# A change to a kernel

A Trainium2 kernel in raw Bass. Each change is traced through the code before it is run; then its result is given, and at the end why.

## The inputs

From the reference program:

~~~python
kernel_name = 'mk_adj_preln_d4_adj_r2_1ae990'
~~~

The reference program's inputs, by name, type and shape:

~~~text
x: float32 [1354, 256]
adj: int32 [1354, 1354]
L0_gnn_W: float32 [256, 256]
L1_gnn_W1: float32 [8, 256, 64]
L1_gnn_a1: float32 [8, 128]
L1_gnn_Wo: float32 [512, 256]
L1_gnn_ao: float32 [512]
L1_gnn_lin1_w: float32 [256, 512]
L1_gnn_lin1_b: float32 [512]
L1_gnn_lin2_w: float32 [512, 256]
L1_gnn_lin2_b: float32 [256]
L2_gnn_in_W: float32 [256, 256]
L2_gnn_in_b: float32 [256]
L2_gnn_out_W: float32 [256, 256]
L2_gnn_out_b: float32 [256]
L2_gnn_r_W: float32 [256, 768]
L2_gnn_r_b: float32 [256]
L2_gnn_z_W: float32 [256, 768]
L2_gnn_z_b: float32 [256]
L2_gnn_h_W: float32 [256, 768]
L2_gnn_h_b: float32 [256]
L2_gnn_o1_W: float32 [256, 256]
L2_gnn_o1_b: float32 [256]
L2_gnn_o2_W: float32 [256, 256]
L2_gnn_o2_b: float32 [256]
L3_gnn_W: float32 [256, 256]
L3_gnn_a: float32 [64]
L3_gnn_gamma: float32 [256]
L3_gnn_beta: float32 [256]
~~~

## The kernel

This version passes the check below. Parts that the changes do not touch are left out, as marked.

~~~python
import concourse.bass as bass
from concourse import mybir
from contextlib import ExitStack
F32 = mybir.dt.float32
F32R = mybir.dt.float32r
F16 = mybir.dt.float16
I32 = mybir.dt.int32
ALU = mybir.AluOpType
ACT = mybir.ActivationFunctionType
AX = mybir.AxisListType
RMAX = bass.bass_isa.ReduceOp.max
N, D = 1354, 256
NT = (N + 127) // 128
NP = NT * 128
# ... lines 15 to 17 left out
class Scope:
    def __init__(self, nc, ctx, tag):
        self.nc, self.ctx, self.tag, self.sems = nc, ctx, tag, []
    def sb(self, name, shape, dt):
        return self.ctx.enter_context(self.nc.sbuf_tensor(f"{self.tag}_{name}", shape, dt))
    def ps(self, name, shape, dt):
        return self.ctx.enter_context(self.nc.psum_tensor(f"{self.tag}_{name}", shape, dt))
    def sem(self, name):
        self.sems.append(self.nc.alloc_semaphore(f"{self.tag}_{name}"))
        return self.sems[-1]
# ... lines 28 to 33 left out
class Chain:
    def __init__(self, eng, sem):
        self.eng, self.sem, self.n = eng, sem, 0
    def done(self, ins):
        self.n += 1
        ins.then_inc(self.sem, 1)
# ... lines 40 to 44 left out
def load_graph(nc, g, x_dram, adj_dram):
    with ExitStack() as ctx:
# ... lines 47 to 58 left out
        block = s.block()
# ... lines 60 to 62 left out
        def _(sp):
            for t in range(NT):
                if t >= NS:
                    u = t - NS
                    sp.wait_ge(even_ok if u % 2 == 0 else odd_ok, u // 2 + 1)
                sp.dma_start(stage[0:rows(t), t % NS, :],
                             adj_dram[t * 128:t * 128 + rows(t), :]).then_inc(arrived[t % NS], 16)
# ... lines 70 to 104 left out
        def _(dve):
# ... lines 106 to 112 left out
            dve.tensor_copy(g.AT[:, 0:8, (NT - 1) * 128:NP], tp8[(NT - 1) % 2][:, :, :]).then_inc(out8, 1)
# ... lines 114 to 120 left out
        def _(pe):
# ... lines 122 to 133 left out
            pe.wait_ge(out8, NT)
            pe.wait_ge(out3, NT)
            for c, (a, w) in enumerate(CHV):
# ... lines 137 to 143 stand in the diff
        mv = s.sb("mv", [128, NT, 2], F32)
        eps = s.sb("eps", [128, 1], F32)
        std, rstd, shift = (s.sb(k, [128, NT], F32) for k in ("std", "rstd", "shift"))
        h = s.sb("h", [128, NT, D], F32)
        tp = [s.ps(f"tp{i}", [128, 2, 256], F32) for i in range(3)]
        v, std_ok, scale_ok, h_ok, turned, out = (
# ... lines 150 to 155 stand in the diff
            c.done(dve.memset(eps[:, :], 1e-5))
            for t in range(NT):
                c.done(dve.bn_stats(stats[:, t, :], g.x[:, t, :]))
            c.wait()
            for t in range(NT):
                c.done(dve.bn_aggr(mv[:, t, :], stats[:, t, :]))
# ... lines 162 to 166 left out
            for n, (a, k) in enumerate(pairs):
                dve.wait_ge(turned, n + 1)
                dve.tensor_copy(g.hT[:, :, a * 128:(a + k) * 128], tp[n % 3][:, :, 0:k * 128]).then_inc(out, 1)
        @block.scalar
        def _(act):
            act.wait_ge(v, 1 + 2 * NT)
            act.activation(std[:, :], mv[:, :, 1], ACT.Sqrt, bias=eps[:, 0:1]).then_inc(std_ok, 1)
            act.wait_ge(scale_ok, 1)
            for t in range(NT):
                act.activation(h[:, t, :], g.x[:, t, :], ACT.Relu, bias=shift[:, t:t + 1],
                               scale=rstd[:, t:t + 1]).then_inc(h_ok, 1)
        @block.tensor
        def _(pe):
            for n, (a, k) in enumerate(pairs):
                if n >= 3:
                    pe.wait_ge(out, n - 2)
                pe.wait_ge(h_ok, a + k)
                for q in range(k):
                    for f in range(2):
# ... lines 186 to 195 stand in the diff
            s = Scope(nc, ctx, "cosp")
            squares = s.sb("squares", [128, 2, D], F32)
# ... lines 198 to 215 stand in the diff
                    for k in range(2):
                        mm = pe.matmul(bank[t % 3][:, 0:D], g.hT[:, k, t * 128:(t + 1) * 128], wT[:, k, :],
                                       start=k == 0, stop=k == 1)
                    mm.then_inc(wh_mm, 1)
                pe.wait_ge(least_ok, 1)
                pe.transpose(bank[3][0:1, 0:128], least[:, :], g.ident[:, :])
                pe.transpose(bank[3][0:1, 128:256], nsq[:, NT - 1:NT], g.ident[:, :]).then_inc(least_mm, 1)
            @block.scalar
            def _(act):
                for t in range(NT):
                    act.wait_ge(wh_out, t + 1)
                    if t >= 2:
                        act.wait_ge(nsq_ok, t - 1)
                    act.activation(squares[:, t % 2, :], wh[:, t, 0:D], ACT.Square,
                                   accum_out=nsq[:, t:t + 1]).then_inc(nsq_ok, 1)
            @block.vector
            def _(dve):
                for t in range(NT):
                    dve.wait_ge(wh_mm, t + 1)
                    dve.tensor_copy(wh[:, t, 0:D], bank[t % 3][:, 0:D]).then_inc(wh_out, 1)
                dve.wait_ge(nsq_ok, NT)
                dve.tensor_reduce(least[:, :], nsq[:, 0:NT - 1], axis=AX.X, op=ALU.min).then_inc(least_ok, 1)
                dve.wait_ge(least_mm, 1)
# ... lines 239 to 246 left out
def cosine_long(nc, g, wh, nsq):
    with ExitStack() as ctx:
# ... lines 249 to 256 left out
        ag = [s.ps(f"ag{i}", [128, 512], F32) for i in range(4)]
        norm_ok, inv_ok, unit_ok, turned, hi_ok, lo_ok, cos_mm, exp_ok, mask_ok, pt_ok, agg_mm, rsum_ok, agg_out, diag_ok = (
            s.sem(k) for k in ("norm_ok", "inv_ok", "unit_ok", "turned", "hi_ok", "lo_ok", "cos_mm", "exp_ok",
                               "mask_ok", "pt_ok", "agg_mm", "rsum_ok", "agg_out", "diag_ok"))
        block = s.block()
        @block.sync
        def _(sp):
            sp.sem_inc(norm_ok, 1)
        @block.gpsimd
        def _(pool):
            pool.sem_inc(norm_ok, 1)
# ... lines 268 to 319 left out
        def _(dve):
# ... lines 321 to 348 left out
            for c, (a, w) in enumerate(CH):
                for t in range(NT):
# ... lines 351 to 358 left out
                    for n, (lo, hi, m) in enumerate(pieces):
                        mask = g.AT[:, t, a + lo:a + hi] if m is None else m
                        ins = dve.tensor_tensor(block_[:, lo:hi], block_[:, lo:hi], mask, ALU.mult)
# ... lines 362 to 367 left out
def cosine_short(nc, g, wT, wh):
    with ExitStack() as ctx:
# ... lines 370 to 381 left out
        sp_passed, wh_mm, wh_out, whT_mm, whT_out, sq_ok, nb_mm, norm_ok, nsq_ok = (
            s.sem(k) for k in ("sp_passed", "wh_mm", "wh_out", "whT_mm", "whT_out", "sq_ok", "nb_mm", "norm_ok", "nsq_ok"))
        dot_mm, dot_used, exp_ok, probs_ok, agg_mm, agg_out, v = (
            s.sem(k) for k in ("dot_mm", "dot_used", "exp_ok", "probs_ok", "agg_mm", "agg_out", "v"))
        block = s.block()
        blocks = [(m, c) for m in range(2) for c in range(3)]
        @block.sync
        def _(sp):
            sp.sem_inc(sp_passed, 1)
# ... lines 391 to 454 left out
        def _(pool):
            for m in range(2):
                pool.wait_ge(whT_out, 3 * m + 3)
                pool.tensor_tensor(sqT[:, m, :], whT[:, m, :], whT[:, m, :], ALU.mult).then_inc(sq_ok, 1)
        @block.vector
        def _(dve):
# ... lines 461 to 476 left out
            for t in range(NT):
# ... lines 478 to 483 left out
                for c, (a, w) in enumerate(CH):
                    n = 3 * t + c
                    dve.wait_ge(dot_mm, n + 1)
                    ins = dve.tensor_tensor(sim[:, t % 2, a:a + w], bank[n % 6][:, 0:w], den[:, t % 2, a:a + w],
# ... lines 488 to 492 left out
            for r in range(NT):
                dve.wait_ge(agg_mm, r + 1)
# ... lines 495 to 501 stand in the diff
        b.wa = s.sb("wa", [128, KT, 2 * H], F32)
        b.sd = s.sb("sd", [128, NT, 2 * H], F32)
        b.hj = s.sb("hj", [128, NT, H], F32)
        b.f = s.sb("f", [128, NT, 2, H], F32)
# ... lines 506 to 529 stand in the diff
        dtop = s.sb("dtop", [2 * H, 2, 2 * H], F32)
        topb = s.sb("topb", [128, 4 * H], F32)
# ... lines 532 to 537 left out
        peaks = s.sb("peaks", [128, 2, NT], F32)
        absmax = s.sb("absmax", [128, 2], F32)
# ... lines 540 to 571 stand in the diff
                for k in range(KT):
                    mm = pe.matmul(sb_[c][0:2 * H, 0:wd], wa[:, k, :], inT[:, k, a:a + wd],
                                   start=k == 0, stop=k == KT - 1)
                mm.then_inc(sd_mm, 1)
            for t in range(NT):
                for k in range(KT):
                    mm = pe.matmul(ag[0][:, t * 2 * H:(t + 1) * 2 * H], inT[:, k, t * 128:(t + 1) * 128], wa[:, k, :],
                                   start=k == 0, stop=k == KT - 1)
# ... lines 580 to 592 stand in the diff
            if H > 1:
                act.activation(b.f[:, :, 1, :], dn[:, :, :], ACT.Exp).then_inc(f_ok, 1)
                act.activation(b.ri[:, :, :], sn[:, :, :], ACT.Exp, scale=-0.8).then_inc(f_ok, 1)
            act.wait_ge(dcol_ok, 1)
            for c, (a, wd) in enumerate(CH):
                ps = sb_[c][0:H, 0:wd]
                act.activation(ps, ps, ACT.Relu, bias=dcol[:, 0:1]).then_inc(relu_ok, 1)
                act.wait_ge(relu_ok, c + 1)
                act.activation(rowf[:, a:a + wd], ps, ACT.Exp, scale=-0.8).then_inc(exp_ok, 1)
# ... lines 602 to 617 stand in the diff
                    if n * KT + k >= 2:
                        dve.wait_ge(wa_ok, n * KT + k - 1)
# ... lines 620 to 625 stand in the diff
                c_.done(dve.tensor_reduce(tops[:, 0, c:c + 1], ps, axis=AX.X, op=ALU.max))
                c_.done(dve.tensor_reduce(tops[:, 1, c:c + 1], ps, axis=AX.X, op=ALU.min))
            c_.wait()
            c_.done(dve.tensor_reduce(top[:, 0:1], tops[:, 0, :], axis=AX.X, op=ALU.max))
            c_.step(dve.tensor_reduce(top[:, 1:2], tops[:, 1, :], axis=AX.X, op=ALU.min))
            c_.step(dve.tensor_tensor(top[:, 1:2], top[:, 0:1], top[:, 1:2], ALU.subtract))
            c_.step(dve.tensor_scalar(dtop[:, 0, :], g.ident[0:2 * H, 0:2 * H], top[:, 0:1], None, ALU.mult))
            dve.tensor_scalar(dtop[:, 1, :], g.ident[0:2 * H, 0:2 * H], top[:, 1:2], None,
                              ALU.mult).then_inc(top_ok, 1)
            dve.wait_ge(topb_mm, 1)
            dve.wait_ge(dn_mm, 1)
# ... lines 637 to 639 left out
            if H > 1:
                c_.step(dve.tensor_tensor(sn[:, :, :], b.sd[:, :, 0:H], tb, ALU.add))
                dve.tensor_scalar(sn[:, :, :], sn[:, :, :], 0.0, None, ALU.max).then_inc(dn_ok, 1)
            dve.tensor_tensor(dn[:, :, :], b.sd[:, :, H:2 * H], tb, ALU.subtract).then_inc(dn_ok, 1)
            c_.step(dve.tensor_tensor(dt[:, :], topb[0:H, H:2 * H], g.ident[0:H, 0:H], ALU.mult))
            dve.tensor_reduce(dcol[:, :], dt[:, :], axis=AX.X, op=ALU.add).then_inc(dcol_ok, 1)
            if H == 1:
                dve.wait_ge(f_ok, 2)
                for t in range(NT):
                    dve.wait_ge(wh_mm, t + 1)
                    c_.done(dve.tensor_copy(val[:, t, O:V1], b.f[:, t, 0, :]))
# ... lines 651 to 663 stand in the diff
                dve.scalar_tensor_tensor(out=absmax[:, 0:1], in0=absmax[:, 1:2], scalar=-1.0, in1=absmax[:, 0:1],
                                         op0=ALU.mult, op1=ALU.max).then_inc(max_ok, 1)
                dve.wait_ge(f_ok, 4)
                c_.step(dve.tensor_scalar(b.f[:, :, :, :], b.f[:, :, :, :], SCALE16, None, ALU.mult))
                dve.wait_ge(max_mm, 1)
                c_.step(dve.tensor_reduce(whmax[:, 0:1], ag[0][0:1, 0:128], axis=AX.X, op=ALU.max))
# ... lines 670 to 678 left out
            dve.wait_ge(hi_ok, 1)
            c_.step(dve.tensor_tensor(b.row[1][:, :], rowf[:, :], b.row[0][:, :].bitcast(F32), ALU.subtract))
def hold(eng, sem, value, passed):
    eng.wait_ge(sem, value)
    eng.sem_inc(passed, 1)
def head_pairs(eng, H, body):
    with eng.Fori(0, H // 2 - 1) as pair:
        body(pair * 2, 0, 2)
# ... lines 687 to 693 stand in the diff
              for k in (min(G, (c[0] + c[1]) // 128 - a),)]
    NG, NB = len(groups), 4
    in_chunk = [[n for n, (a, k) in enumerate(groups) if c[0] <= a * 128 < c[0] + c[1]] for c in CH]
    val, hj = b.val, b.hj
# ... lines 698 to 709 stand in the diff
            s.sem(k) for k in ("sel_ok", "vf_ok", "vhi_ok", "vlo_ok", "vneg_ok", "s_mm", "row_ok", "neg_ok", "agg_mm",
                               "agg_out", "sum_ok", "val_ok", "passed"))
        block = s.block()
        @block.sync
        def _(sp):
            sp.sem_inc(passed, 1)
        @block.tensor
        def _(pe):
            def rows(h, e, c):
# ... lines 719 to 723 left out
                pe.matmul(sb_[c][:, 0:wd], sel[e][:, :], b.row[1][:, a:a + wd], start=False, stop=True).then_inc(s_mm, 1)
# ... lines 725 to 789 left out
        def _(act):
# ... lines 791 to 806 left out
            def head(h, e, follow):
                act.wait_ge(val_ok, h + 1)
                for c in range(3):
                    if follow:
                        rows(h + 1, c)
                    for n in in_chunk[c]:
                        a, k = groups[n]
                        act.wait_ge(agg_mm, NG * h + n + 1)
                        act.activation(parts[e][:, a:a + k, :, :],
                                       ag[n % NB][:, 0:k * 4 * V1].rearrange("p (i q o) -> p i q o", q=4, o=V1),
                                       ACT.Copy).then_inc(agg_out, 1)
# ... lines 818 to 834 left out
def gat_one_head(nc, g, tag, O, b):
    V1 = O + 1
    NB = 4
    with ExitStack() as ctx:
        s = Scope(nc, ctx, tag)
        sel = s.sb("sel", [1, 128], F32R)
        row = s.sb("row", [128, 3, 512], F32)
        pt = [s.sb(f"pt{c}", [128, NT, CH[c][1]], F32) for c in range(3)]
        sb_ = [s.ps(f"sb{i}", [128, 512], F32) for i in range(3)]
        ag = [s.ps(f"ag{i}", [128, 512], F32) for i in range(NB)]
        sel_ok, s_mm, row_ok, pt_ok, agg_mm, agg_out, sp_passed = (
            s.sem(k) for k in ("sel_ok", "s_mm", "row_ok", "pt_ok", "agg_mm", "agg_out", "sp_passed"))
        block = s.block()
        @block.sync
        def _(sp):
            sp.sem_inc(sp_passed, 1)
        @block.gpsimd
        def _(pool):
            pool.tensor_copy(sel[:, :], g.ones[0:1, :]).then_inc(sel_ok, 1)
        @block.tensor
        def _(pe):
            pe.wait_ge(sel_ok, 1)
            for c, (a, wd) in enumerate(CH):
                pe.matmul(sb_[c][:, 0:wd], sel[:, :], b.row[0][:, a:a + wd], start=True, stop=False)
                pe.matmul(sb_[c][:, 0:wd], sel[:, :], b.row[1][:, a:a + wd], start=False, stop=True).then_inc(s_mm, 1)
# ... lines 860 to 870 left out
        def _(act):
            for c, (a, wd) in enumerate(CH):
                act.wait_ge(s_mm, c + 1)
                act.activation(row[:, c, 0:wd], sb_[c][:, 0:wd], ACT.Copy).then_inc(row_ok, 1)
            for r in range(NT):
                act.wait_ge(agg_mm, r + 1)
                act.activation(g.sums1[:, r, :], ag[r % NB][:, 0:V1], ACT.Copy).then_inc(agg_out, 1)
        @block.vector
        def _(dve):
            for c, (a, wd) in enumerate(CH):
                dve.wait_ge(row_ok, c + 1)
                for t in range(NT):
# ... lines 883 to 894 stand in the diff
        e = s.sb("e", [128, NP], F32)
        bias = s.sb("bias", [128, NP], F32)
        p = s.sb("p", [128, NP], F32)
# ... lines 898 to 910 stand in the diff
            pool.wait_ge(copied, 1)
            pool.wait_ge(val_ok, NT)
            pool.sem_inc(a_ok, 1)
            with pool.Fori(0, H) as h:
                pool.wait_ge(a_ok, NT * h + 1)
                pool.sem_inc(passed, 1)
                pool.tensor_copy(wab[:, :, :], b.wa[:, :, bass.ds(h + H, 1)].broadcast_to([128, KT, 128])).then_inc(copied, 1)
# ... lines 918 to 924 stand in the diff
                for k in range(KT):
                    mm = pe.matmul(bank[t % 2][:, 0:HO], inT[:, k, t * 128:(t + 1) * 128], w[:, k, :],
                                   start=k == 0, stop=k == KT - 1)
                mm.then_inc(wh_mm, 1)
            with pe.Fori(0, H) as h:
                pe.wait_ge(copied, 2 * h + 3)
                for c, (a, wd) in enumerate(CH):
# ... lines 932 to 934 left out
                    mm.then_inc(d_mm, 1)
                for r in range(NT):
                    pe.wait_ge(pn_ok, NT * h + r + 1)
# ... lines 938 to 940 left out
                    mm.then_inc(t_mm, 1)
                    pe.wait_ge(t_ok, 3 * (NT * h + r) + 3)
                    for t in range(NT):
                        mm = pe.matmul(bank[0][:, 0:V1], pT[:, t, :], vh[:, t, :], start=t == 0, stop=t == NT - 1)
                    mm.then_inc(a_mm, 1)
        @block.scalar
        def _(act):
            with act.Fori(0, H) as h:
                for r in range(NT):
                    act.wait_ge(sc_ok, NT * h + r + 1)
                    act.activation(p[:, 0:N], e[:, 0:N], ACT.Exp, bias=neg[:, 0:1],
                                   accum_out=total[:, 0:1]).then_inc(p_ok, 1)
                    act.wait_ge(a_mm, NT * h + r + 1)
                    act.sem_inc(passed, 1)
                    dst = val[:, r, bass.ds(h * V1, V1)] if H > 1 else g.sums1[:, r, :]
                    act.activation(dst, bank[0][:, 0:V1], ACT.Copy).then_inc(a_ok, 1)
        @block.vector
        def _(dve):
# ... lines 959 to 967 left out
            with dve.Fori(0, H) as h:
                for c, (a, wd) in enumerate(CH):
                    dve.wait_ge(d_mm, 3 * h + c + 1)
                    dve.tensor_copy(drow[:, a:a + wd], bank[2 + c][:, 0:wd]).then_inc(d_ok, 1)
                dve.wait_ge(d_ok, 3 * h + 3)
                for r in range(NT):
                    base = first + S * (NT * h + r)
                    dve.wait_ge(a_ok, NT * h + r + 1)
# ... lines 976 to 983 left out
                    dve.tensor_reduce(neg[:, :], e[:, 0:N], axis=AX.X, op=ALU.max).then_inc(v, 1)
                    dve.wait_ge(v, base + 5)
                    dve.tensor_scalar(neg[:, :], neg[:, :], -1.0, None, ALU.mult).then_inc(sc_ok, 1)
                    dve.wait_ge(p_ok, NT * h + r + 1)
                    dve.reciprocal(inv[:, :], total[:, :]).then_inc(v, 1)
                    dve.wait_ge(v, base + 6)
                    dve.tensor_scalar(p[:, 0:N], p[:, 0:N], inv[:, 0:1], None, ALU.mult).then_inc(pn_ok, 1)
                    dve.wait_ge(t_mm, NT * h + r + 1)
                    for q in range(3):
# ... lines 993 to 999 stand in the diff
        s = Scope(nc, ctx, tag)
        inv = s.sb("inv", [128, NT, H], F32)
        xn, e, y = (s.sb(k, [128, 2, HO], F32) for k in ("xn", "e", "y"))
# ... lines 1003 to 1008 stand in the diff
            r4 = raw[:, :, :].rearrange("p t (h o) -> p t h o", o=V1)
            c.step(dve.reciprocal(inv[:, :, :], r4[:, :, :, O]))
            def finish(t):
                b = t % 2
                dve.wait_ge(exp_ok, t + 1)
# ... lines 1014 to 1016 left out
                dve.scalar_tensor_tensor(out=y[:, b, :], in0=xn[:, b, :], scalar=0.0, in1=e[:, b, :],
                                         op0=ALU.max, op1=ALU.add).then_inc(y_ok, 1)
            for t in range(NT):
                b = t % 2
                if t >= 2:
                    dve.wait_ge(y_ok, t - 1)
# ... lines 1023 to 1029 left out
        def _(act):
            for t in range(NT + 1):
                if t < NT:
                    act.wait_ge(neg_ok, t + 1)
                    act.activation(e[:, t % 2, :], e[:, t % 2, :], ACT.Exp).then_inc(exp_ok, 1)
                if t >= 1:
                    act.wait_ge(turned, t)
                    act.activation(outT[:, :, (t - 1) * 128:t * 128], tp[(t - 1) % 3][:, :, :],
                                   ACT.Copy).then_inc(out, 1)
        @block.tensor
        def _(pe):
            for t in range(NT):
                pe.wait_ge(y_ok, t + 1)
                if t >= 3:
                    pe.wait_ge(out, t - 2)
# ... lines 1045 to 1062 stand in the diff
            diff = s.sb("diff", [128, NT, N], F16)
            most = s.sb("most", [128, 4], F32)
            v, most_ok, all_ok = s.sem("v"), s.sem("most_ok"), s.sem("all_ok")
            @block.gpsimd
# ... lines 1067 to 1081 stand in the diff
                    pe.wait_ge(z_ok, n - 3)
                for k in range(2):
                    mm = pe.matmul(bank[n % 4][:, 0:w], w1[:, k, m * 128:(m + 1) * 128], inT[:, k, a:a + w],
                                   start=k == 0, stop=k == 1)
                mm.then_inc(z_mm, 1)
            for t in range(NT):
                pe.wait_ge(z_ok, F * (t // 4 + 1))
                if t >= 4:
                    pe.wait_ge(y_ok, t - 3)
                for k in range(F):
                    pe.matmul(bank[4 + t % 4][:, 0:D], z[:, k, t * 128:(t + 1) * 128], w2[:, k, :],
                              start=k == 0, stop=False)
# ... lines 1094 to 1100 stand in the diff
                act.activation(z[:, m, a:a + w], bank[n % 4][:, 0:w], func, bias=b1[:, m:m + 1]).then_inc(z_ok, 1)
        @block.vector
        def _(dve):
            if check_symmetry:
                c = Chain(dve, v)
                c.step(dve.tensor_tensor(diff[:, :, :], g.A[:, :, 0:N], g.AT[:, :, 0:N], ALU.subtract))
                dve.tensor_reduce(most[:, 0:1], diff[:, :, :], axis=AX.XY, op=ALU.max).then_inc(most_ok, 1)
                dve.wait_ge(all_ok, 1)
                c.step(dve.tensor_scalar(g.symmetric[:, :], most[0:1, 1:2], 0.0, None, ALU.is_le))
            for t in range(NT):
                dve.wait_ge(y_mm, t + 1)
                dve.tensor_tensor(g.x[:, t, :], bank[4 + t % 4][:, 0:D], g.x[:, t, :], ALU.add).then_inc(y_ok, 1)
STATE_SCALE = 1024.0
def gated_graph(nc, g, d):
    symmetric = nc.values_load(g.symmetric[0:1, 0:1], min_val=0, max_val=1)
    with nc.If(symmetric == 1):
        gated_network(nc, g, d, "s", 1)
    with nc.Else():
        gated_network(nc, g, d, "a", 2)
# ... lines 1120 to 1128 left out
def gate_weights(nc, g, d, tag, sides, gw, bw, deg, nm):
    with ExitStack() as ctx:
# ... lines 1131 to 1145 left out
        w_in, v, lhs_ok, g_mm, hi_ok, lo_ok, b_mm, b_ok, d_mm, d_ok, turned, nhi, nlo = (
            s.sem(k) for k in ("w_in", "v", "lhs_ok", "g_mm", "hi_ok", "lo_ok", "b_mm", "b_ok", "d_mm", "d_ok",
                               "turned", "nhi", "nlo"))
        block = s.block()
# ... lines 1150 to 1152 left out
        n_in = 16 * 10
        @block.sync
        def _(sp):
            for i, name in enumerate(("in_W", "out_W")):
                sp.dma_start(win[:, i, :, :], d[name].rearrange("(k p) o -> p k o", p=128)).then_inc(w_in, 16)
            for i, name in enumerate(("r_WT", "z_WT", "h_WT")):
                sp.dma_start(wst[:, :, i * D:(i + 1) * D],
                             d[name].rearrange("(k p) o -> p k o", p=128)).then_inc(w_in, 16)
            for i, name in enumerate(("in_b", "out_b")):
                sp.dma_start(bcol[:, i, :], d[name]).then_inc(w_in, 16)
            for i, name in enumerate(("r_b", "z_b", "h_b")):
                sp.dma_start(brow[:, i * D:(i + 1) * D], d[name].unsqueeze(0)).then_inc(w_in, 16)
# ... lines 1165 to 1218 left out
        def _(act):
            for n, (side, k, half) in enumerate(prods):
                act.wait_ge(g_mm, n + 1)
                act.activation(gw[0][:, 2 * side + k, half * HALF:(half + 1) * HALF], bank[n % 4][:, 0:HALF],
                               ACT.Copy).then_inc(hi_ok, 1)
            for k in range(2):
                act.activation(gw[0][:, own + k, :], wst[:, 4 + k, :], ACT.Copy).then_inc(hi_ok, 1)
            for t in range(NT):
                act.wait_ge(turned, t + 1)
                act.activation(nm[0][:, t, :], bank[t % 4][:, 0:D], ACT.Copy, scale=STATE_SCALE).then_inc(nhi, 1)
        @block.vector
        def _(dve):
# ... lines 1231 to 1251 left out
            for q, (a, w) in enumerate(CHV):
                dve.wait_ge(d_mm, q + 1)
                dve.tensor_copy(deg[:, a:a + w], bank[6 + q % 2][0:6, 0:w]).then_inc(d_ok, 1)
# ... lines 1255 to 1258 left out
def gated_steps(nc, g, tag, sides, gw, bw, deg, nm):
    M = 2 * sides
    STEPS = 5
    CW = 512
    FT = [t for c in range(3) for t in [(4 * c, min(4, NT - 4 * c))]]
    with ExitStack() as ctx:
        s = Scope(nc, ctx, "step" + tag)
        uv = [[s.sb(f"uv{b}{p}", [128, M, CW], F32R) for p in range(2)] for b in range(2)]
        st = [s.sb(f"st{p}", [128, 2, CW], F32R) for p in range(2)]
        rs = [s.sb(f"rs{p}", [128, 2, CW], F32R) for p in range(2)]
        rsf, r, z, ht = (s.sb(k, [128, 2, CW], F32) for k in ("rsf", "r", "z", "ht"))
        sums = [s.ps(f"sums{i}", [128, 512], F32) for i in range(2)]
        gate = [s.ps(f"gate{i}", [128, 512], F32) for i in range(6)]
        sums_mm, sums_hi, sums_lo = s.sem("sums_mm"), s.sem("sums_hi"), s.sem("sums_lo")
        sp_passed = s.sem("sp_passed")
        st_hi, st_lo, rz_mm, h_mm, gate_out = (s.sem(k) for k in ("st_hi", "st_lo", "rz_mm", "h_mm", "gate_out"))
        rs_ok, rs_hi, rs_lo, upd, new_ok = (s.sem(k) for k in ("rs_ok", "rs_hi", "rs_lo", "upd", "new_ok"))
        last_mm, last_hi, last_lo = (s.sem(k) for k in ("last_mm", "last_hi", "last_lo"))
        block = s.block()
        uses = [("sum", c, m) for c in range(3) for m in range(M)]
# ... lines 1279 to 1288 left out
        def _(pool):
            pool.sem_inc(sums_lo, 2)
            pool.sem_inc(gate_out, 6)
            pool.sem_inc(rz_mm, 4)
            pool.sem_inc(h_mm, 2)
            pool.sem_inc(last_lo, 2)
# ... lines 1295 to 1375 left out
        def _(sp):
            sp.sem_inc(sp_passed, 1)
# ... lines 1378 to 1506 left out
def batchnorm_out(nc, g, raw, H, O, gamma_dram, beta_dram, out_dram):
    V1 = O + 1
    with ExitStack() as ctx:
# ... lines 1510 to 1517 left out
        v, w_in, hp_ok, sum_mm, sq_ok, var_ok, std_ok, cen_ok, pre_ok, relu_ok, x_ok, stored = (
            s.sem(k) for k in ("v", "w_in", "hp_ok", "sum_mm", "sq_ok", "var_ok", "std_ok", "cen_ok", "pre_ok",
                               "relu_ok", "x_ok", "stored"))
        block = s.block()
        @block.sync
        def _(sp):
            sp.dma_start(gb[:, 0, :], gamma_dram.partition_broadcast(128)).then_inc(w_in, 16)
            sp.dma_start(gb[:, 1, :], beta_dram.partition_broadcast(128)).then_inc(w_in, 16)
            for t in range(NT):
                k = 128 if t < NT - 1 else TAIL
                sp.wait_ge(x_ok, t + 1)
                sp.dma_start(out_dram[t * 128:t * 128 + k, :], g.x[0:k, t, :]).then_inc(stored, 16)
            sp.wait_ge(stored, 16 * NT)
        @block.tensor
        def _(pe):
            for b, (src, ok) in enumerate(((hp, hp_ok), (sq, sq_ok))):
                for t in range(NT):
                    k = 128 if t < NT - 1 else TAIL
                    pe.wait_ge(ok, t + 1)
                    mm = pe.matmul(bank[b][:, 0:D], g.ones[0:k, :], src[0:k, t, :], start=t == 0, stop=t == NT - 1)
                mm.then_inc(sum_mm, 1)
        @block.scalar
        def _(act):
            for t in range(NT):
                act.wait_ge(cen_ok, t + 1)
                act.activation(sq[:, t, :], hp[:, t, :], ACT.Square).then_inc(sq_ok, 1)
            act.wait_ge(var_ok, 1)
            act.activation(tmp[:, :], tmp[:, :], ACT.Sqrt, bias=eps[:, 0:1]).then_inc(std_ok, 1)
        @block.vector
        def _(dve):
# ... lines 1548 to 1561 left out
            dve.wait_ge(w_in, 32)
# ... lines 1563 to 1572 left out
def program(nc, d, out):
    with ExitStack() as ctx:
# ... lines 1575 to 1577 left out
        g.AT = s.sb("AT", [128, NT, NP], F16)
        g.x = s.sb("x", [128, NT, D], F32)
        g.hT = s.sb("hT", [128, 2, NP], F32)
        g.ident = s.sb("ident", [128, 128], F32)
        g.ident16 = s.sb("ident16", [128, 128], F16)
        g.ones = s.sb("ones", [128, 128], F32)
# ... lines 1584 to 1609 stand in the diff
    import concourse.bacc as _bacc
    from concourse import mybir as _mybir
# ... lines 1612 to 1639 left out
~~~

## The check

Each version is built for the chip and then run in the instruction-level simulator with its race detector on. The run must end, and the outputs must be finite and agree with the reference within bounds. A version can fail by a data race, a semaphore race, a deadlock, NaN or inf, wrong values, a read of memory that it has not written, or a refusal by the build. The simulator fills memory that was never written with NaN and refuses most reads of bytes that still belong to an earlier tile.

## Change 1, to the kernel above

~~~diff
--- before.py
+++ after.py
@@ -137,7 +137,17 @@
                 for t in range(NT):
                     mm = pe.matmul(deg[c][:, 0:w], one16[:, :], g.AT[:, t, a:a + w], start=t == 0, stop=t == NT - 1)
                 mm.then_inc(deg_mm, 1)
-def layernorm_relu(nc, g, tag):
+def by_partition(dram):
+    return dram.rearrange("(k p) o -> p k o", p=128)
+def fetch(block, s, loads):
+    @block.sync
+    def _(sp):
+        if loads:
+            fetched = s.sem("fetched")
+            for buffer, source in loads:
+                sp.dma_start(buffer, source).then_inc(fetched, 16)
+            sp.wait_ge(fetched, 16 * len(loads))
+def layernorm_relu(nc, g, tag, loads=()):
     with ExitStack() as ctx:
         s = Scope(nc, ctx, tag)
         stats = s.sb("stats", [128, NT, 6], F32)
@@ -150,6 +160,7 @@
             s.sem(k) for k in ("v", "std_ok", "scale_ok", "h_ok", "turned", "out"))
         pairs = [(a, min(2, NT - a)) for a in range(0, NT, 2)]
         block = s.block()
+        fetch(block, s, loads)
         @block.vector
         def _(dve):
             c = Chain(dve, v)
@@ -186,10 +197,9 @@
                         mm = pe.transpose(tp[n % 3][:, f, q * 128:(q + 1) * 128],
                                           h[:, a + q, f * 128:(f + 1) * 128], g.ident[:, :])
                 mm.then_inc(turned, 1)
-def cosine_attention(nc, g, wT_dram):
+def cosine_attention(nc, g, wT):
     with ExitStack() as outer:
         so = Scope(nc, outer, "cos")
-        wT = so.sb("wT", [128, 2, D], F32)
         wh = so.sb("wh", [128, NT, D + 1], F32)
         nsq = so.sb("nsq", [128, NT], F32)
         with ExitStack() as ctx:
@@ -198,18 +208,14 @@
             least = s.sb("least", [128, 1], F32)
             least1 = s.sb("least1", [1, 1], F32)
             bank = [s.ps(f"bank{i}", [128, 512], F32) for i in range(4)]
-            w_in, wh_mm, wh_out, nsq_ok, least_ok, least_mm, v = (
-                s.sem(k) for k in ("w_in", "wh_mm", "wh_out", "nsq_ok", "least_ok", "least_mm", "v"))
+            wh_mm, wh_out, nsq_ok, least_ok, least_mm, v = (
+                s.sem(k) for k in ("wh_mm", "wh_out", "nsq_ok", "least_ok", "least_mm", "v"))
             block = s.block()
-            @block.sync
-            def _(sp):
-                sp.dma_start(wT[:, :, :], wT_dram.rearrange("(k p) o -> p k o", p=128)).then_inc(w_in, 16)
             @block.gpsimd
             def _(pool):
                 pool.memset(wh[:, :, D:D + 1], 1.0).then_inc(v, 1)
             @block.tensor
             def _(pe):
-                pe.wait_ge(w_in, 16)
                 for t in range(NT):
                     if t >= 3:
                         pe.wait_ge(wh_out, t - 2)
@@ -495,7 +501,9 @@
                 c_.step(dve.reciprocal(rsum[:, r:r + 1], bank[r % 8][:, D:D + 1]))
                 dve.scalar_tensor_tensor(out=g.x[:, r, :], in0=bank[r % 8][:, 0:D], scalar=rsum[:, r:r + 1],
                                          in1=g.x[:, r, :], op0=ALU.mult, op1=ALU.add).then_inc(agg_out, 1)
-def gat(nc, g, tag, inT, KT, w_dram, ai_dram, aj_dram, H, O, val):
+def gat(nc, g, tag, inT, KT, space, H, O, val):
+    w = space[:, 0:KT * H * O].rearrange("p (k o) -> p k o", o=H * O)
+    ab = space[:, KT * H * O:(KT + 2) * H * O].rearrange("p (k o) -> p k o", o=H * O)
     with ExitStack() as ctx:
         s = Scope(nc, ctx, tag)
         b = Graph()
@@ -506,24 +514,22 @@
         b.ri = s.sb("ri", [128, NT, H], F32)
         b.row = [s.sb(f"row{p}", [H, NP], F32R) for p in range(2)]
         b.val = val
-        gat_prelude(nc, g, tag + "p", inT, KT, w_dram, ai_dram, aj_dram, H, O, b)
+        gat_prelude(nc, g, tag + "p", inT, KT, w, ab, H, O, b)
         near = nc.values_load(g.near[0:1, 0:1], min_val=0, max_val=1)
         with nc.If(near == 1):
             if H > 1:
-                gat_heads(nc, g, tag + "h", H, O, b)
+                gat_heads(nc, g, tag + "h", H, O, b, space)
             else:
                 gat_one_head(nc, g, tag + "h", O, b)
         with nc.Else():
-            gat_rowwise(nc, g, tag + "r", inT, KT, w_dram, H, O, b)
+            gat_rowwise(nc, g, tag + "r", inT, KT, w, H, O, b)
 SPREAD = 60.0
 SPREAD16, WH_LOW, WH_HIGH, SCALE16 = 10.0, 0.5, 15.9, 4096.0
-def gat_prelude(nc, g, tag, inT, KT, w_dram, ai_dram, aj_dram, H, O, b):
+def gat_prelude(nc, g, tag, inT, KT, w, ab, H, O, b):
     HO, V1 = H * O, O + 1
     val, wa = b.val, b.wa
     with ExitStack() as ctx:
         s = Scope(nc, ctx, tag)
-        w = s.sb("w", [128, KT, HO], F32)
-        ab = s.sb("ab", [128, 2, HO], F32)
         prod = s.sb("prod", [128, 2, HO], F32)
         tops = s.sb("tops", [2 * H, 2, 3], F32)
         top = s.sb("top", [2 * H, 2], F32)
@@ -540,32 +546,22 @@
         rowf = s.sb("rowf", [H, NP], F32)
         sb_ = [s.ps(f"sb{i}", [128, 512], F32) for i in range(3)]
         ag = [s.ps(f"ag{i}", [128, 512], F32) for i in range(5)]
-        v, w_in, a_in, wa_ok, sd_mm, top_ok, topb_mm, dn_mm, dn_ok, f_ok, wh_mm, val_ok, dcol_ok, relu_ok, exp_ok, hi_ok = (
-            s.sem(k) for k in ("v", "w_in", "a_in", "wa_ok", "sd_mm", "top_ok", "topb_mm", "dn_mm", "dn_ok", "f_ok",
+        v, wa_ok, sd_mm, top_ok, topb_mm, dn_mm, dn_ok, f_ok, wh_mm, val_ok, dcol_ok, relu_ok, exp_ok, hi_ok = (
+            s.sem(k) for k in ("v", "wa_ok", "sd_mm", "top_ok", "topb_mm", "dn_mm", "dn_ok", "f_ok",
                                "wh_mm", "val_ok", "dcol_ok", "relu_ok", "exp_ok", "hi_ok"))
         peak_ok, max_ok, max_mm = (s.sem(k) for k in ("peak_ok", "max_ok", "max_mm"))
         block = s.block()
-        @block.sync
-        def _(sp):
-            sp.dma_start(w[:, :, :], w_dram.rearrange("(k p) o -> p k o", p=128)).then_inc(w_in, 16)
-            for n, a in enumerate((ai_dram, aj_dram)):
-                k = a.shape[0]
-                for r in range(HO // k):
-                    sp.dma_start(ab[:, n, r * k:(r + 1) * k], a.partition_broadcast(128)).then_inc(a_in, 16)
-        n_in = 16 * (HO // ai_dram.shape[0] + HO // aj_dram.shape[0])
+        early = 6 if H > 1 else 3
         @block.tensor
         def _(pe):
-            pe.wait_ge(w_in, 16)
             def wh(t):
                 if t >= 3:
                     pe.wait_ge(val_ok, t - 2)
-                    if H > 1:
-                        pe.wait_ge(peak_ok, 2 * (t - 2))
                 for k in range(KT):
                     mm = pe.matmul(ag[2 + t % 3][:, 0:HO], inT[:, k, t * 128:(t + 1) * 128], w[:, k, :],
                                    start=k == 0, stop=k == KT - 1)
                 mm.then_inc(wh_mm, 1)
-            for t in range(3):
+            for t in range(early):
                 wh(t)
             pe.wait_ge(wa_ok, 2 * KT)
             for c, (a, wd) in enumerate(CH):
@@ -580,13 +576,20 @@
             mm.then_inc(dn_mm, 1)
             pe.wait_ge(top_ok, 1)
             pe.matmul(ag[1][:, 0:4 * H], g.ones[0:2 * H, :], dtop[:, :, :], start=True, stop=True).then_inc(topb_mm, 1)
-            for t in range(3, NT):
+            for t in range(early, NT):
                 wh(t)
             if H > 1:
                 pe.wait_ge(max_ok, 1)
                 pe.transpose(ag[0][0:1, 0:128], absmax[:, 0:1], g.ident[:, :]).then_inc(max_mm, 1)
         @block.scalar
         def _(act):
+            def copy(t):
+                act.wait_ge(wh_mm, t + 1)
+                act.activation(val[:, t, :].rearrange("p (h o) -> p h o", o=V1)[:, :, 0:O],
+                               ag[2 + t % 3][:, 0:HO].rearrange("p (h o) -> p h o", o=O), ACT.Copy).then_inc(val_ok, 1)
+            if H > 1:
+                for t in range(early):
+                    copy(t)
             act.wait_ge(dn_ok, 2 if H > 1 else 1)
             act.activation(b.f[:, :, 0, :], dn[:, :, :], ACT.Exp, scale=0.2).then_inc(f_ok, 1)
             act.activation(b.hj[:, :, :], dn[:, :, :], ACT.Exp, scale=0.8).then_inc(f_ok, 1)
@@ -602,16 +605,15 @@
             act.wait_ge(exp_ok, 3)
             act.activation(b.row[0][:, :], rowf[:, :], ACT.Copy).then_inc(hi_ok, 1)
             if H > 1:
-                for t in range(NT):
-                    act.wait_ge(wh_mm, t + 1)
-                    act.activation(val[:, t, :].rearrange("p (h o) -> p h o", o=V1)[:, :, 0:O],
-                                   ag[2 + t % 3][:, 0:HO].rearrange("p (h o) -> p h o", o=O),
-                                   ACT.Copy).then_inc(val_ok, 1)
+                for t in range(early, NT):
+                    copy(t)
         @block.vector
         def _(dve):
             c_ = Chain(dve, v)
-            dve.wait_ge(w_in, 16)
-            dve.wait_ge(a_in, n_in)
+            def peak(t):
+                dve.wait_ge(val_ok, t + 1)
+                for n, op in enumerate((ALU.max, ALU.min)):
+                    dve.tensor_reduce(peaks[:, n, t:t + 1], vals[:, t, :, 0:O], axis=AX.XY, op=op).then_inc(peak_ok, 1)
             for n in range(2):
                 for k in range(KT):
                     q = (n * KT + k) % 2
@@ -620,6 +622,11 @@
                     c_.step(dve.tensor_tensor(prod[:, q, :], w[:, k, :], ab[:, n, :], ALU.mult))
                     dve.tensor_reduce(wa[:, k, n * H:(n + 1) * H], prod[:, q, :].rearrange("p (h o) -> p h o", h=H),
                                       axis=AX.X, op=ALU.add).then_inc(wa_ok, 1)
+            if H > 1:
+                vals = val[:, :, :].rearrange("p t (h o) -> p t h o", o=V1)
+                c_.done(dve.memset(vals[:, :, :, O], 1.0))
+                for t in range(early - 1):
+                    peak(t)
             for c, (a, wd) in enumerate(CHV):
                 dve.wait_ge(sd_mm, c + 1)
                 ps = sb_[c][0:2 * H, 0:wd]
@@ -651,13 +658,8 @@
                     dve.tensor_tensor(val[:, t, 0:O], ag[2 + t % 3][:, 0:O], b.f[:, t, 0, :].broadcast_to([128, O]),
                                       ALU.mult).then_inc(val_ok, 1)
             else:
-                vals = val[:, :, :].rearrange("p t (h o) -> p t h o", o=V1)
-                c_.done(dve.memset(vals[:, :, :, O], 1.0))
-                for t in range(NT):
-                    dve.wait_ge(val_ok, t + 1)
-                    for n, op in enumerate((ALU.max, ALU.min)):
-                        dve.tensor_reduce(peaks[:, n, t:t + 1], ag[2 + t % 3][:, 0:HO], axis=AX.X,
-                                          op=op).then_inc(peak_ok, 1)
+                for t in range(early - 1, NT):
+                    peak(t)
                 dve.wait_ge(peak_ok, 2 * NT)
                 c_.done(dve.tensor_reduce(absmax[:, 0:1], peaks[:, 0, :], axis=AX.X, op=ALU.max))
                 c_.step(dve.tensor_reduce(absmax[:, 1:2], peaks[:, 1, :], axis=AX.X, op=ALU.min))
@@ -687,7 +689,7 @@
         body(pair * 2 + 1, 1, 2)
     body(H - 2, 0, 1)
     body(H - 1, 1, 0)
-def gat_heads(nc, g, tag, H, O, b):
+def gat_heads(nc, g, tag, H, O, b, space):
     V1 = O + 1
     G = 2 if 8 * V1 <= 512 else 1
     groups = [(a, k) for c in CH for a in range(c[0] // 128, (c[0] + c[1]) // 128, G)
@@ -698,12 +700,12 @@
     with ExitStack() as ctx:
         s = Scope(nc, ctx, tag)
         sel = [s.sb(f"sel{e}", [H, 128], F32R) for e in range(2)]
-        vf = s.sb("vf", [128, NT, 2, V1], F32)
+        vf = g.hT[:, :, :].rearrange("p f i -> p (f i)")[:, 0:NT * 2 * V1].rearrange("p (t q o) -> p t q o", q=2, o=V1)
+        both = space[:, 0:NT * 2 * V1].rearrange("p (t q o) -> p t q o", q=2, o=V1)
         vv = [s.sb(f"vv{e}", [128, NT, 6, V1], F16) for e in range(2)]
         row = s.sb("row", [128, 3, 512], F32)
         neg = [s.sb(f"neg{c}", [128, NT, CH[c][1]], F16) for c in range(3)]
         parts = [s.sb(f"parts{e}", [128, NT, 4, V1], F32) for e in range(2)]
-        both = s.sb("both", [128, NT, 2, V1], F32)
         sb_ = [s.ps(f"sb{i}", [128, 512], F32) for i in range(3)]
         ag = [s.ps(f"ag{i}", [128, 512], F32) for i in range(NB)]
         sel_ok, vf_ok, vhi_ok, vlo_ok, vneg_ok, s_mm, row_ok, neg_ok, agg_mm, agg_out, sum_ok, val_ok, passed = (
@@ -883,12 +885,11 @@
                     dve.scalar_tensor_tensor(out=pt[c][:, t, :], in0=row[:, c, 0:wd], scalar=b.hj[:, t, 0:1],
                                              in1=g.AT[:, t, a:a + wd], op0=ALU.max, op1=ALU.mult).then_inc(pt_ok, 1)
 NEG = -9e15
-def gat_rowwise(nc, g, tag, inT, KT, w_dram, H, O, b):
+def gat_rowwise(nc, g, tag, inT, KT, w, H, O, b):
     V1, HO = O + 1, H * O
     val = b.val
     with ExitStack() as ctx:
         s = Scope(nc, ctx, tag)
-        w = s.sb("w", [128, KT, HO], F32)
         wab = s.sb("wab", [128, KT, 128], F32)
         vh = s.sb("vh", [128, NT, V1], F32)
         drow = s.sb("drow", [128, NP], F32)
@@ -898,13 +899,13 @@
         pT = s.sb("pT", [128, NT, 128], F32)
         neg, total, inv = (s.sb(k, [128, 1], F32) for k in ("neg", "total", "inv"))
         bank = [s.ps(f"bank{i}", [128, 512], F32) for i in range(8)]
-        w_in, wh_mm, val_ok, copied, d_mm, d_ok, v, sc_ok, p_ok, pn_ok, t_mm, t_ok, a_mm, a_ok, passed = (
-            s.sem(k) for k in ("w_in", "wh_mm", "val_ok", "copied", "d_mm", "d_ok", "v", "sc_ok", "p_ok", "pn_ok",
+        wh_mm, val_ok, copied, d_mm, d_ok, v, sc_ok, p_ok, pn_ok, t_mm, t_ok, a_mm, a_ok, passed = (
+            s.sem(k) for k in ("wh_mm", "val_ok", "copied", "d_mm", "d_ok", "v", "sc_ok", "p_ok", "pn_ok",
                                "t_mm", "t_ok", "a_mm", "a_ok", "passed"))
         block = s.block()
         @block.sync
         def _(sp):
-            sp.dma_start(w[:, :, :], w_dram.rearrange("(k p) o -> p k o", p=128)).then_inc(w_in, 16)
+            sp.sem_inc(passed, 1)
         @block.gpsimd
         def _(pool):
             pool.memset(p[:, N:NP], 0.0).then_inc(copied, 1)
@@ -918,7 +919,6 @@
                 pool.tensor_copy(vh[:, :, :], val[:, :, bass.ds(h * V1, V1)]).then_inc(copied, 1)
         @block.tensor
         def _(pe):
-            pe.wait_ge(w_in, 16)
             for t in range(NT):
                 if t >= 2:
                     pe.wait_ge(val_ok, t - 1)
@@ -993,7 +993,7 @@
                         k = min(4, NT - 4 * q)
                         dve.tensor_copy(pT[:, 4 * q:4 * q + k, :],
                                         bank[5 + q][:, 0:k * 128].rearrange("p (t i) -> p t i", i=128)).then_inc(t_ok, 1)
-def normalise_elu(nc, g, tag, raw, H, O, outT):
+def normalise_elu(nc, g, tag, raw, H, O, outT, loads=()):
     HO, V1 = H * O, O + 1
     F = HO // 128
     with ExitStack() as ctx:
@@ -1003,6 +1003,7 @@
         tp = [s.ps(f"tp{i}", [128, F, 128], F32) for i in range(3)]
         v, neg_ok, exp_ok, y_ok, turned, out = (s.sem(k) for k in ("v", "neg_ok", "exp_ok", "y_ok", "turned", "out"))
         block = s.block()
+        fetch(block, s, loads)
         @block.vector
         def _(dve):
             c = Chain(dve, v)
@@ -1045,18 +1046,14 @@
                 for f in range(F):
                     mm = pe.transpose(tp[t % 3][:, f, :], y[:, t % 2, f * 128:(f + 1) * 128], g.ident[:, :])
                 mm.then_inc(turned, 1)
-def mlp(nc, g, tag, inT, w1T_dram, b1_dram, func, w2T_dram, b2_dram, check_symmetry=False):
-    M = w1T_dram.shape[1]
-    F = M // 128
+def mlp(nc, g, tag, inT, weights, func, check_symmetry=False):
+    w1, b1, w2, b2 = weights
+    F = w2.shape[1]
     with ExitStack() as ctx:
         s = Scope(nc, ctx, tag)
-        w1 = s.sb("w1", [128, 2, M], F32)
-        w2 = s.sb("w2", [128, F, D], F32)
-        b1 = s.sb("b1", [128, F], F32)
-        b2 = s.sb("b2", [1, D], F32)
         z = s.sb("z", [128, F, NP], F32)
         bank = [s.ps(f"bank{i}", [128, 512], F32) for i in range(8)]
-        w_in, z_mm, z_ok, y_mm, y_ok = (s.sem(k) for k in ("w_in", "z_mm", "z_ok", "y_mm", "y_ok"))
+        z_mm, z_ok, y_mm, y_ok = (s.sem(k) for k in ("z_mm", "z_ok", "y_mm", "y_ok"))
         block = s.block()
         blocks = [(c, m) for c in range(3) for m in range(F)]
         if check_symmetry:
@@ -1067,15 +1064,8 @@
             def _(pool):
                 pool.wait_ge(most_ok, 1)
                 pool.partition_all_reduce(most[:, 1:2], most[:, 0:1], 128, RMAX).then_inc(all_ok, 1)
-        @block.sync
-        def _(sp):
-            sp.dma_start(w1[:, :, :], w1T_dram.rearrange("(k p) o -> p k o", p=128)).then_inc(w_in, 16)
-            sp.dma_start(b1[:, :], b1_dram).then_inc(w_in, 16)
-            sp.dma_start(w2[:, :, :], w2T_dram.rearrange("(k p) o -> p k o", p=128)).then_inc(w_in, 16)
-            sp.dma_start(b2[:, :], b2_dram.unsqueeze(0)).then_inc(w_in, 16)
         @block.tensor
         def _(pe):
-            pe.wait_ge(w_in, 64)
             for n, (c, m) in enumerate(blocks):
                 a, w = CH[c]
                 if n >= 4:
@@ -1094,7 +1084,6 @@
                 pe.matmul(bank[4 + t % 4][:, 0:D], g.ones[0:1, :], b2[:, :], start=False, stop=True).then_inc(y_mm, 1)
         @block.scalar
         def _(act):
-            act.wait_ge(w_in, 64)
             for n, (c, m) in enumerate(blocks):
                 a, w = CH[c]
                 act.wait_ge(z_mm, n + 1)
@@ -1584,26 +1573,54 @@
         g.fewest = s.sb("fewest", [128, 1], F32)
         g.near = s.sb("near", [1, 1], I32)
         g.symmetric = s.sb("symmetric", [1, 1], I32)
+        def attention_weights(scope, name, KT, H, O, w_dram, ai_dram, aj_dram):
+            HO = H * O
+            space = scope.sb(name + "w", [128, (KT + 2) * HO], F32)
+            loads = [(space[:, 0:KT * HO].rearrange("p (k o) -> p k o", o=HO), by_partition(w_dram))]
+            for n, a in enumerate((ai_dram, aj_dram)):
+                k = a.shape[0]
+                loads += [(space[:, i:i + k], a.partition_broadcast(128))
+                          for i in range((KT + n) * HO, (KT + n + 1) * HO, k)]
+            return space, loads
+        def mlp_weights(scope, name, w1_dram, b1_dram, w2_dram, b2_dram):
+            F = w2_dram.shape[0] // 128
+            w1 = scope.sb(name + "w1", [128, 2, F * 128], F32)
+            b1 = scope.sb(name + "b1", [128, F], F32)
+            w2 = scope.sb(name + "w2", [128, F, D], F32)
+            b2 = scope.sb(name + "b2", [1, D], F32)
+            return (w1, b1, w2, b2), [(w1[:, :, :], by_partition(w1_dram)), (b1[:, :], b1_dram),
+                                      (w2[:, :, :], by_partition(w2_dram)), (b2[:, :], b2_dram.unsqueeze(0))]
         load_graph(nc, g, d["x"], d["adj"])
-        layernorm_relu(nc, g, "ln0")
-        cosine_attention(nc, g, d["L0_WT"])
-        layernorm_relu(nc, g, "ln1")
-        with ExitStack() as c2:
-            val8 = Scope(nc, c2, "l1v").sb("val8", [128, NT, 8 * 65], F32)
-            gat(nc, g, "gat8", g.hT, 2, d["L1_W1"], d["L1_ai"], d["L1_aj"], 8, 64, val8)
-            x1T = Scope(nc, c2, "l1x").sb("x1T", [128, 4, NP], F32)
-            normalise_elu(nc, g, "elu8", val8, 8, 64, x1T)
+        with ExitStack() as c0:
+            wT = Scope(nc, c0, "l0").sb("wT", [128, 2, D], F32)
+            layernorm_relu(nc, g, "ln0", [(wT[:, :, :], by_partition(d["L0_WT"]))])
+            cosine_attention(nc, g, wT)
+        with ExitStack() as c1:
+            s1 = Scope(nc, c1, "l1")
+            val8 = s1.sb("val8", [128, NT, 8 * 65], F32)
+            with ExitStack() as c2:
+                space, loads = attention_weights(Scope(nc, c2, "l1"), "a", 2, 8, 64, d["L1_W1"], d["L1_ai"], d["L1_aj"])
+                layernorm_relu(nc, g, "ln1", loads)
+                gat(nc, g, "gat8", g.hT, 2, space, 8, 64, val8)
+            x1T = s1.sb("x1T", [128, 4, NP], F32)
+            space, loads = attention_weights(s1, "b", 4, 1, 256, d["L1_Wo"], d["L1_aoi"], d["L1_aoj"])
+            normalise_elu(nc, g, "elu8", val8, 8, 64, x1T, loads)
             g.sums1 = val8[:, :, 0:257]
-            gat(nc, g, "gat1", x1T, 4, d["L1_Wo"], d["L1_aoi"], d["L1_aoj"], 1, 256, val8[:, :, 257:514])
-            normalise_elu(nc, g, "elu1", g.sums1, 1, 256, g.hT)
-        mlp(nc, g, "mlp1", g.hT, d["L1_lin1"], d["L1_b1"], ACT.Relu, d["L1_lin2"], d["L1_b2"], check_symmetry=True)
-        layernorm_relu(nc, g, "ln2")
-        gated_graph(nc, g, d)
-        mlp(nc, g, "mlp2", g.hT, d["o1_WT"], d["o1_b"], ACT.Tanh, d["o2_WT"], d["o2_b"])
-        layernorm_relu(nc, g, "ln3")
+            gat(nc, g, "gat1", x1T, 4, space, 1, 256, val8[:, :, 257:514])
+            weights, loads = mlp_weights(s1, "m", d["L1_lin1"], d["L1_b1"], d["L1_lin2"], d["L1_b2"])
+            normalise_elu(nc, g, "elu1", g.sums1, 1, 256, g.hT, loads)
+            mlp(nc, g, "mlp1", g.hT, weights, ACT.Relu, check_symmetry=True)
         with ExitStack() as c3:
-            val3 = Scope(nc, c3, "l3").sb("val3", [128, NT, 8 * 33], F32)
-            gat(nc, g, "gat3", g.hT, 2, d["L3_WT"], d["L3_ai"], d["L3_aj"], 8, 32, val3)
+            weights, loads = mlp_weights(Scope(nc, c3, "l2"), "m", d["o1_WT"], d["o1_b"], d["o2_WT"], d["o2_b"])
+            layernorm_relu(nc, g, "ln2", loads)
+            gated_graph(nc, g, d)
+            mlp(nc, g, "mlp2", g.hT, weights, ACT.Tanh)
+        with ExitStack() as c4:
+            s3 = Scope(nc, c4, "l3")
+            val3 = s3.sb("val3", [128, NT, 8 * 33], F32)
+            space, loads = attention_weights(s3, "a", 2, 8, 32, d["L3_WT"], d["L3_ai"], d["L3_aj"])
+            layernorm_relu(nc, g, "ln3", loads)
+            gat(nc, g, "gat3", g.hT, 2, space, 8, 32, val3)
             batchnorm_out(nc, g, val3, 8, 32, d["L3_gamma"], d["L3_beta"], out)
 def kernel(**inputs):
     import numpy as _np
~~~

### Trace

1. Hunks in order.
 - `by_partition`, `fetch`: a sync body and a semaphore `fetched` per block.
 - `layernorm_relu` and `normalise_elu` take `loads`.
 - `cosine_attention`: `wT` becomes an argument; its DMA, `w_in` and the PE wait go.
 - `gat`: `w` and `ab` become views of `space`.
 - `gat_prelude`: `w`, `ab`, `w_in`, `a_in` go; `early`, `copy`, `peak` reorder PE, ACT and DVE work on banks `ag[2..4]`.
 - `gat_heads`: `vf` goes on `g.hT`, `both` on `space`.
 - `gat_rowwise`: `w` is passed in; sync increments `passed`.
 - `mlp`: weights are passed in; `w_in` and its waits go.
 - `program`: weight buffers are allocated outside the stages, with new scopes.

2. Fetch ordering. `sp.dma_start(buffer, source).then_inc(fetched, 16)` runs for each load, then `sp.wait_ge(fetched, 16 * len(loads))`. For "a": one weight DMA plus the broadcasts, all counted by `len(loads)`. The Trainium skill, on DMA and descriptors, says only the full 16 per DMA means the data landed; here only the full total is awaited, so shared counting is harmless. The consumers are in later blocks, behind the sync body that ends on this wait. Block entry and exit are not printed, but `batchnorm_out` likewise ends on `sp.wait_ge(stored, 16 * NT)`. `s.sem` is called after `s.block()`, as `mlp` does with `most_ok`; `Scope.sem` appends to the same list.

3. Do the views match the fetched bytes? For gat8, KT=2, HO=512: `w` is columns 0:1024, `ab` 1024:2048, and loads fill 0:1024, then from `(KT + n) * HO` = 1024 and 1536. For gat1, KT=4, HO=256: 0:1024, then 1024 and 1280, ending at 1536. For gat3, 0:512, then 512 and 768, ending at 1024. All are written before the prelude.

4. Prelude, H=8, early=6. PE: wh(0..2) fill banks `ag[2]`, `ag[3]`, `ag[4]`; wh(3) waits `val_ok` 1, wh(5) waits 3. ACT starts with copy(0..5), needing only `wh_mm`. So PE reaches `wait_ge(wa_ok, 4)`. DVE makes the four `wa_ok` first, then the memset, then peak(0..4), which needs `val_ok` 5 from ACT copy(4). No cycle. wh(6) waits 4 and wh(8) waits 6, both covered by the early copies; wh(9) waits 7, given by copy(6) after ACT passes `dn_ok` and `dcol_ok`, which DVE issues before its late peaks. wh(10) waits 8. peak(5..10) follow.

5. Does dropping the `peak_ok` wait expose a bank? `peak` now reads `vals[:, t, :, 0:O]`, SBUF, after `val_ok` t+1; the only reader of `ag[2 + t % 3]` for H=8 is the ACT copy, whose `val_ok` wh(t+3) waits on. The memset touches column O only, and peaks read 0:O. `peak_ok` reaches 5*2+6*2 = 22 = 2*NT. The reduction over XY covers H*O values as the old one did. For H=1, early=3 and DVE keeps making `val_ok`; the order is the old one.

6. Aliases. `vf` and `both` need 11*2*65 = 1430 floats for gat8; `g.hT` has 2816 and `space` 2048. For gat3, 726 against 2816 and 1024. `gat_heads` takes no `inT`, and after gat8 the printed next writer of `g.hT` is the elu1 stage; `x1T` feeds gat1. The row-wise branch still reads `inT` and `w`, but is the other arm of the If. These hold.

7. Removed waits. `cosine_attention`, `mlp` and `gat_rowwise` lose each `w_in` wait with its DMA. `sp.sem_inc(passed, 1)` only adds to a semaphore that no printed line waits on.

8. Space: what now lives across stages? Base, bytes per partition: `g.AT` 11*1408*2 = 30976; `g.A` is declared on left-out lines, but is indexed `g.A[:, :, 0:N]` beside AT, so 30976 if shaped alike (29788 at least); `x` 11264; `hT` 11264; `ident`, `ident16`, `ones` 1280. Sum 85760.

9. gat8 heads after the change: val8 11*520*4 = 22880; space 8192; wa, sd, hj, f, ri 2240; `row` pair 11264; sel 1024; vv 17160; row 6144; neg 30976; parts 22880. With the base: 208520. Before: minus 8192, plus `vf` and `both` 11440, giving 211768. So this stage shrinks. The skill's SBUF page gives 224 KiB active less 16 KiB descriptor scratch: 229376 - 16384 = 212992. The old sum sat just below that.

10. gat1, `gat_one_head`, now. `space` "b" is in `s1` and stays alive, with `val8` and `x1T`. It holds (4+2)*256*4 = 6144. Before, `w` and `ab` lived only in the prelude scope, closed before `gat_one_head`. Now:
 - base 85760, val8 22880: 108640
 - x1T 4*1408*4 = 22528: 131168
 - space 6144: 137312
 - wa 32, sd 88, hj 44, f 88, ri 44: 137608
 - `b.row`, two of [1, 1408] F32R: 11264, reserved on all partitions: 148872
 - sel 512, row 6144: 155528
 - pt over the three chunks, 11*1408*4 = 61952: 217480

 The old sum is 211336, below about 208 KiB; the new one is about 4,500 above it. With `g.A` at its smallest, 29788, it is still 216292. No alias was made in `gat_one_head`: `pt`, `row` and `sel` keep their own buffers, and nothing is freed from `val8` or `x1T`.

11. Could the reserve be smaller? The builder call is on left-out lines, so a smaller scratch cannot be excluded. The two passing sums, 211768 and 211336, both stop just short of 212992, which agrees with the 208 KiB figure.

12. The mlp2 weights are likewise live through `gated_graph`; the shapes of `gw`, `bw`, `deg` and `nm` are left out, so that total cannot be formed.

13. Weighing. Synchronisation, aliases and fetched bytes close. The finding is step 10: gat1's single-head scope asks for about 4.4 KiB more per partition than is usable, and allocation would be refused before anything runs. The doubt is only the scratch size. Forecast: the build refuses for lack of space.

Verdict before the run: the build refuses it (chance of passing: 24 in 100).

### Result

The version was refused by the build.

~~~text
AssertionError: ran out of SBUF while allocating tensor gat1h_pt2 (dt.float32[128, 11, 384]); need 16896B, have 12096B (base=217248, top=229344)
  line 1609, in program: gat(nc, g, "gat1", x1T, 4, space, 1, 256, val8[:, :, 257:514])
  line 523, in gat: gat_one_head(nc, g, tag + "h", O, b)
  line 844, in gat_one_head: pt = [s.sb(f"pt{c}", [128, NT, CH[c][1]], F32) for c in range(3)]
  line 22, in sb: return self.ctx.enter_context(self.nc.sbuf_tensor(f"{self.tag}_{name}", shape, dt))
~~~

## Trying a fix

Step 10 found this: `gat1h_pt2` needs 16896 bytes where 12096 remain, a shortfall of 4800, because `space` outlives the prelude. `row` in `gat_one_head` holds 6144 bytes, exactly the size of the now idle `space`, so it can lie there and the early fetch stays.

~~~diff
--- before.py
+++ after.py
@@ -521,5 +521,5 @@
                 gat_heads(nc, g, tag + "h", H, O, b, space)
             else:
-                gat_one_head(nc, g, tag + "h", O, b)
+                gat_one_head(nc, g, tag + "h", O, b, space)
         with nc.Else():
             gat_rowwise(nc, g, tag + "r", inT, KT, w, H, O, b)
@@ -835,5 +835,5 @@
                                                  op0=ALU.is_ge, op1=ALU.mult).then_inc(neg_ok, 1)
             head_pairs(dve, H, head)
-def gat_one_head(nc, g, tag, O, b):
+def gat_one_head(nc, g, tag, O, b, space):
     V1 = O + 1
     NB = 4
@@ -841,5 +841,5 @@
         s = Scope(nc, ctx, tag)
         sel = s.sb("sel", [1, 128], F32R)
-        row = s.sb("row", [128, 3, 512], F32)
+        row = space[:, 0:3 * 512].rearrange("p (c i) -> p c i", i=512)
         pt = [s.sb(f"pt{c}", [128, NT, CH[c][1]], F32) for c in range(3)]
         sb_ = [s.ps(f"sb{i}", [128, 512], F32) for i in range(3)]
~~~

The base at `gat1h_pt2` falls by 6144 to 211104, so 18240 bytes remain for 16896. `row` overwrites weights that only the finished prelude and the other arm read. The risk is a later refusal: mlp1 now sits beside `val8`, `x1T` and `space`, and the mlp2 weights live through `gated_graph`, whose buffers are partly left out. That hidden total weighs more than the alias. Chance of passing: 66 in 100.

The patched version was refused by the build.

~~~text
AssertionError: ran out of SBUF while allocating tensor stepa_ht (dt.float32[128, 2, 512]); need 4096B, have 3744B (base=225600, top=229344)
  line 1117, in gated_network: gated_steps(nc, g, tag, sides, gw, bw, deg, nm)
  line 1258, in gated_steps: rsf, r, z, ht = (s.sb(k, [128, 2, CW], F32) for k in ("rsf", "r", "z", "ht"))
  line 1258, in <genexpr>: rsf, r, z, ht = (s.sb(k, [128, 2, CW], F32) for k in ("rsf", "r", "z", "ht"))
  line 22, in sb: return self.ctx.enter_context(self.nc.sbuf_tensor(f"{self.tag}_{name}", shape, dt))
~~~

### A second try, on top of the first

The first fault is gone: `gat1h_pt2` is placed, and a refusal it hid now shows. `stepa_ht` needs 4096 bytes and 3744 remain, so 352 are missing. `program` allocates the mlp2 weights in `c3` ahead of `gated_graph`, so they stay live through `gated_steps`; before the change they began inside `mlp`, after the network had closed. Among them `b2`, shaped `[1, D]`, reserves 1024 bytes on every partition although it fills only one. A repair has to supply 352 bytes. Aliasing the step buffers would rest on left-out lines. Holding back `b2` alone suffices: `mlp` allocates it and its sync body fetches it, with a PE wait before the second product, its only user. The large `w1` and `w2`, and `b1`, remain fetched early. The shared helper treats mlp1 alike.

~~~diff
--- before.py
+++ after.py
@@ -1048,8 +1048,9 @@
                 mm.then_inc(turned, 1)
 def mlp(nc, g, tag, inT, weights, func, check_symmetry=False):
-    w1, b1, w2, b2 = weights
+    w1, b1, w2, b2_row = weights
     F = w2.shape[1]
     with ExitStack() as ctx:
         s = Scope(nc, ctx, tag)
+        b2 = s.sb("b2", [1, D], F32)
         z = s.sb("z", [128, F, NP], F32)
         bank = [s.ps(f"bank{i}", [128, 512], F32) for i in range(8)]
@@ -1057,4 +1058,8 @@
         block = s.block()
         blocks = [(c, m) for c in range(3) for m in range(F)]
+        b2_in = s.sem("b2_in")
+        @block.sync
+        def _(sp):
+            sp.dma_start(b2[:, :], b2_row).then_inc(b2_in, 16)
         if check_symmetry:
             diff = s.sb("diff", [128, NT, N], F16)
@@ -1075,4 +1080,5 @@
                                    start=k == 0, stop=k == 1)
                 mm.then_inc(z_mm, 1)
+            pe.wait_ge(b2_in, 16)
             for t in range(NT):
                 pe.wait_ge(z_ok, F * (t // 4 + 1))
@@ -1588,7 +1594,6 @@
             b1 = scope.sb(name + "b1", [128, F], F32)
             w2 = scope.sb(name + "w2", [128, F, D], F32)
-            b2 = scope.sb(name + "b2", [1, D], F32)
-            return (w1, b1, w2, b2), [(w1[:, :, :], by_partition(w1_dram)), (b1[:, :], b1_dram),
-                                      (w2[:, :, :], by_partition(w2_dram)), (b2[:, :], b2_dram.unsqueeze(0))]
+            return (w1, b1, w2, b2_dram.unsqueeze(0)), [(w1[:, :, :], by_partition(w1_dram)), (b1[:, :], b1_dram),
+                                                        (w2[:, :, :], by_partition(w2_dram))]
         load_graph(nc, g, d["x"], d["adj"])
         with ExitStack() as c0:
~~~

The base at `stepa_ht` falls by 1024 to 224576; 4096 more gives 228672, leaving 672 below the top. `stepa_ht` is the last printed SBUF buffer there. The full count of 16 on `b2_in` covers the one load before PE reads `b2`. `mlp` totals are unchanged. The remaining risk is a runtime fault that neither refusal let show, since no version has yet reached the simulator; the third attention stage is smaller and should fit. Chance of passing: 80 in 100.

The patched version passed the check.

The run confirms that both refusals are gone and that `b2_in` orders the fetch; the patched version was not run on a chip. The patch cures the faults. It gives up the early fetch of `b2` in both calls of `mlp`, though mlp1 had been allocated without that. The forecast's "no version has yet reached the simulator" is false of the kernel above, which passed the check; it holds only for the versions with change 1.

## Why change 1 failed

The rule comes from the messages: each tensor must fit between `base` and `top`, and `base` already lies past every buffer whose scope is still open.

For the one-head stage, `w` and `ab` stood before the change in the scope of `gat_prelude`, which closed before `gat_one_head` allocated. That protected the same `row` and `pt` lines.

The second fault follows the same rule. Before the change `mlp` opened its weight buffers only after `gated_graph` had returned, so `gated_steps` never had to share the space with them. A buffer of one partition still counts in full, because its bytes are reserved on all 128.

On a chip. The build refuses this version, so no program exists and nothing reaches a chip.

The trace in hindsight. The forecast was right. Step 10 decided it: the fetched weights outlive the prelude, and `gat_one_head` keeps its own `row` and `pt`. Its listed sums recount correctly.

Step 13 is off in amount: "about 4.4 KiB more per partition than is usable"; the message gives 16896 - 12096 = 4800 B, about 4.7 KiB. The listed buffers before `pt2` make 200584 B against a base of 217248, a gap of 16664 B; likely the 16384 B scratch plus 280 B of unlisted buffers and padding.

Steps 8 and 11 rested on left-out lines, the shape of `g.A` and the scratch size. The result settles the doubt whether a smaller scratch would make room. Step 12 named the place of the second fault but could not form its total; the first try's run showed it, 352 B short. The patched version also bears out, for the arms of each If that its run takes, the finding of steps 2 to 7 that fetches, order and aliases hold.

To carry over. When loads are moved ahead of a stage, add up SBUF for every later scope that now opens while the weight buffer is still live, not only for the scope it left; here the one-head branch overflowed after the prelude had closed, and behind it the gated steps did too.
